# A change to a kernel

A Trainium2 kernel in raw Bass. Each change is traced through the code before it is run; then its result is given, and at the end why.

## The inputs

From the reference program:

~~~python
kernel_name = 'mk_decoder_postln_d1_seqx_r8_b4d205'
~~~

The reference program's inputs, by name, type and shape:

~~~text
x: float32 [32, 64, 128]
ctx_1024: float32 [32, 64, 128]
L0_attn_Wqkv: float32 [384, 128]
L0_attn_Wout: float32 [128, 128]
L0_xattn_Wq: float32 [128, 128]
L0_xattn_bq: float32 [128]
L0_xattn_Wk: float32 [128, 128]
L0_xattn_bk: float32 [128]
L0_xattn_Wv: float32 [128, 128]
L0_xattn_bv: float32 [128]
L0_xattn_Wo: float32 [128, 128]
L0_xattn_bo: float32 [128]
L0_ffn_Wr: float32 [128, 8]
L0_ffn_W1: float32 [8, 128, 512]
L0_ffn_b1: float32 [8, 512]
L0_ffn_W2: float32 [8, 512, 128]
L0_ffn_b2: float32 [8, 128]
~~~

## The kernel

This version passes the check below. Parts that the changes do not touch are left out, as marked.

~~~python
from contextlib import ExitStack
import concourse.bass as bass
from concourse import mybir
import numpy as np
F32 = mybir.dt.float32
ALU = mybir.AluOpType
ACT = mybir.ActivationFunctionType
AX = mybir.AxisListType
P = 128
BATCH, SEQ, D = 32, 64, 128
PAIRS = BATCH // 2
HEADS, DH = 16, 8
# ... lines 13 to 16 left out
E = 8
FF = 512
FJ = FF // P
TOPK = 2
CAP = int(SEQ / E * 1.25)
PSLOT = 2 * CAP
ESLOT = PAIRS * PSLOT
DSLOT = E * PSLOT
BSLOT = E * CAP
A, B = 0, 1
def need(eng, sem, count):
    if isinstance(count, int) and count <= 0:
        return
    eng.wait_ge(sem, count)
def capped(n):
    return min(n, PAIRS) if isinstance(n, int) else n
def peeled(eng, count, body, first=1):
    for m in range(first):
        body(m)
    with eng.Fori(first, count) as m:
        body(m)
# ... lines 38 to 47 left out
def decoder_kernel(nc, t_in, out):
    with ExitStack() as ctx:
        def sb(name, shape):
            return ctx.enter_context(nc.sbuf_tensor(name, shape, F32))
        def sem(name):
            return ctx.enter_context(nc.semaphore(name))
        def sem2(name):
            return [sem(name + "_self"), sem(name + "_cross")]
        xT = sb("xT", [P, PAIRS * P])
        cT = sb("cT", [P, PAIRS * P])
        xnat = sb("xnat", [P, PAIRS, D])
        x1b_all = sb("x1b_all", [P, PAIRS, D])
        x2_all = sb("x2_all", [P, PAIRS, D])
        logits = sb("logits", [P, PAIRS, E])
        ident = sb("ident", [P, P])
        hmask = sb("hmask", [P, 4, SEQ])
        before = sb("before", [P, P])
        rank = sb("rank", [P, E])
        slotno = sb("slotno", [P, PSLOT])
        wq = [sb("wq_self", [P, D]), sb("wq_cross", [P, D])]
        wk = [sb("wk_self", [P, D]), sb("wk_cross", [P, D])]
        wv = [sb("wv_self", [P, D]), sb("wv_cross", [P, D])]
        wo = [sb("wo_self", [P, D]), sb("wo_cross", [P, D])]
        ones_sel = sb("ones_sel", [P, 2, 32])
        bias = sb("bias", [P, 4])
        bo_row = sb("bo_row", [1, D])
        ones_row = sb("ones_row", [1, P])
        bv_cols = sb("bv_cols", [P, P])
        bo_all = sb("bo_all", [P, D])
        wr = sb("wr", [P, E])
        b1 = sb("b1", [P, E, FJ])
        b2 = sb("b2", [P, E])
# ... lines 80 to 82 left out
        QZ = [sb(f"QZ{n}", [P, 2, 4, SEQ]) for n in (A, B)]
        KM = [sb(f"KM{n}", [P, 2, 4, SEQ]) for n in (A, B)]
        VB = [sb(f"VB{n}", [P, 8, 96]) for n in (A, B)]
        MX = [sb(f"MX{n}", [P, 2, 8]) for n in (A, B)]
        PZ = [sb(f"PZ{n}", [P, 2, 8, SEQ]) for n in (A, B)]
# ... lines 88 to 91 left out
        R = [sb(f"R{n}", [P, D]) for n in (A, B)]
# ... lines 93 to 96 left out
        XN = [sb(f"XN{n}", [P, D]) for n in (A, B)]
        x2T = sb("x2T", [P, P])
        rmax = sb("rmax", [P, PAIRS])
        rz = sb("rz", [P, PAIRS, E])
        prob = sb("prob", [P, PAIRS, E])
        pick = [sb(f"pick{k}", [P, PAIRS, E]) for k in range(TOPK)]
        cand = sb("cand", [P, PAIRS, E])
# ... lines 104 to 118 stand in the diff
        S_bank = [bank[0], bank[1]]
        PT_bank = [bank[2], bank[3]]
        QV_bank = bank[4]
        K_bank = bank[5]
# ... lines 123 to 129 stand in the diff
        qv_done, k_done = sem2("qv_done"), sem2("k_done")
        qz_ready, vb_ready, km_ready = sem2("qz_ready"), sem2("vb_ready"), sem2("km_ready")
        s_done, mx_ready, z_ready, p_ready = sem2("s_done"), sem2("mx_ready"), sem2("z_ready"), sem2("p_ready")
        clip_go, clip_ready = [sem("clip_go0"), sem("clip_go1")], sem("clip_ready")
        t_done, pt_ready, pv_done = sem2("t_done"), sem2("pt_ready"), sem2("pv_done")
        den_ready, rec_ready, on_ready, y_done = sem("den_ready"), sem2("rec_ready"), sem2("on_ready"), sem2("y_done")
        r_ready, st_ready, mv_ready, ve_ready = sem2("r_ready"), sem2("st_ready"), sem2("mv_ready"), sem2("ve_ready")
        rs_ready, xn_ready, xt_done, xt_ready = sem2("rs_ready"), sem2("xn_ready"), sem2("xt_done"), sem2("xt_ready")
        x1b_ready, x2_kept, lg_done, lg_ready = sem("x1b_ready"), sem("x2_kept"), sem("lg_done"), sem("lg_ready")
# ... lines 139 to 158 stand in the diff
            def load(dst, name, s, view=None):
                src = t_in[name] if view is None else view
                sp.dma_start(dst, src).then_inc(s, 16)
                return 1
            half = PAIRS * P // 8
            n = load(xT[:, 0:half], "xT", first_in, t_in["xT"][:, 0:half])
            n += load(wq[A][:], "wq_self", first_in) + load(wk[A][:], "wk_self", first_in)
            n += load(wv[A][:], "wv_self", first_in) + load(hmask[:], "hmask", first_in)
            n += load(ident[:], "ident", first_in)
            assert n == FIRST
            n = load(wo[A][:], "wo_self", rest_in) + load(ones_sel[:], "ones_sel", rest_in) + load(xnat[:], "xnat", rest_in)
            n += load(xT[:, half:], "xT", rest_in, t_in["xT"][:, half:])
            n += load(cT[:], "cT", rest_in)
            for dst, name in ((wq[B], "wq_cross"), (wk[B], "wk_cross"), (wv[B], "wv_cross"), (wo[B], "wo_cross"),
                              (bias, "bias"), (bo_row, "bo_row"), (wr, "wr"), (b1, "b1"),
# ... lines 174 to 188 stand in the diff
                    sp.dma_start(out[bass.ds(2 * m + k, 1)].rearrange("o t c -> t (o c)"), res[k][:]).then_inc(out_done, 16)
            sp.wait_ge(out_done, 16 * PAIRS)
        @block.gpsimd
        def _(pool):
            for n in (A, B):
                nc.gpsimd.memset(QZ[n][:], 0.0)
                nc.gpsimd.memset(VB[n][:], 0.0)
# ... lines 196 to 203 stand in the diff
                nc.gpsimd.tensor_copy(xs[n][:], src.unsqueeze(2).broadcast_to([P, 2, 2, SEQ])).then_inc(xs_ready[n], 1)
            def power(n, u):
                need(pool, ve_ready[n], u + 1)
                nc.gpsimd.tensor_tensor(RS[n][:], VE[n][:], mhalf[:], ALU.pow).then_inc(rs_ready[n], 1)
            def clip(u, b):
                pool.wait_ge(zero_ready, 1)
# ... lines 210 to 212 left out
            def keep_x1(u):
                need(pool, xn_ready[A], u + 1)
                if isinstance(u, int):
                    pool.wait_ge(bo_ready, 1)
                nc.gpsimd.tensor_tensor(x1b_all[:, bass.ds(u, 1)].rearrange("p o c -> p (o c)"), XN[A][:],
                                        bo_all[:], ALU.add).then_inc(x1b_ready, 1)
            def keep_x2(u):
                need(pool, xn_ready[B], u + 1)
# ... lines 221 to 226 stand in the diff
                if u1 is not None:
                    clip(u1, 0)
# ... lines 229 to 234 stand in the diff
                    keep_x2(u3)
# ... lines 236 to 274 stand in the diff
                need(act, qv_done[n], u + 1)
                need(act, s_done[n], 2 * u)
                for g in range(4):
                    r = slice(32 * g, 32 * g + 32)
                    src = QV_bank[r, 0:P].rearrange("p (b q) -> p b q", b=2)
                    if n == A:
                        last = nc.scalar.activation(QZ[n][r, :, g], src, ACT.Copy)
                    else:
                        last = nc.scalar.activation(QZ[n][r, :, g], src, ACT.Identity, bias=bias[r, 0:1])
                last.then_inc(qz_ready[n], 1)
            def spread_values(n, u):
                need(act, pv_done[n], 2 * u)
                src = QV_bank[:, P:3 * P].rearrange("p (m g h d) -> p m g h d", g=2, h=2, d=DH)
                dst = VB[n][:].rearrange("p m (h j) -> p m h j", h=2)
                for hl in range(2):
                    r = slice(64 * hl, 64 * hl + 64)
                    last = nc.scalar.activation(dst[r, :, :, DH * hl:DH * hl + DH], src[r, :, :, hl], ACT.Copy)
                last.then_inc(vb_ready[n], 1)
# ... lines 293 to 296 left out
            def turned_probs(n, u, b):
                need(act, t_done[n], 2 * u + b + 1)
                need(act, pv_done[n], 2 * u + b - 1)
                nc.scalar.activation(PT[n][:, b].rearrange("p m q -> p (m q)"), PT_bank[n][:], ACT.Copy)\
                    .then_inc(pt_ready[n], 1)
            def turned_x(n, u):
                need(act, xt_done[n], u + 1)
                if n == A:
                    need(act, qv_done[B], u)
                    nc.scalar.activation(x1T[:].rearrange("p b q -> p (b q)"), Y_bank[:, P:2 * P], ACT.Copy)\
                        .then_inc(xt_ready[n], 1)
                else:
                    need(act, lg_done, u)
# ... lines 310 to 319 stand in the diff
                    exponentials(A, u1, 0)
                if u2 is not None:
# ... lines 322 to 327 stand in the diff
                if u1 is not None:
                    turned_probs(A, u1, 0)
                if u2 is not None:
# ... lines 331 to 357 stand in the diff
                    act.wait_ge(ye_done[k], m)
                nc.scalar.activation(HT[k][:, j], bank[j][:, 0:ESLOT], ACT.Relu,
                                     bias=b1[:, bass.ds(e, 1), j]).then_inc(h_ready_act, 1)
            def experts(m):
                for k in range(2):
                    e = 2 * m + k
                    for j in (0, 2):
                        hidden(e, k, j, m)
# ... lines 366 to 372 stand in the diff
                experts(m)
            def keep_turned(m):
                for k in range(2):
                    act.wait_ge(ygt_done[k], m + 1)
                    need(act, c_done[k], m)
                    nc.scalar.activation(yg[k][0:BSLOT].rearrange("p n c -> p (n c)"), bank[k][0:BSLOT, :], ACT.Copy)\
                        .then_inc(yg_ready[k], 1)
            peeled(act, PAIRS // 2, keep_turned)
        @block.tensor
        def _(pe):
            mm = nc.tensor.matmul
            def project(n, u):
                need(pe, xs_ready[n], u + 1)
                def bank_read(ready):
                    need(pe, ready[A], u if n == A else capped(u + 2))
                    need(pe, ready[B], u - 1 if n == A else u)
# ... lines 389 to 394 stand in the diff
                last.then_inc(qv_done[n], 1)
                bank_read(km_ready)
                mm(K_bank[:, 0:P], wk[n][:], xs[n][:, :, 0], start=True, stop=True).then_inc(k_done[n], 1)
            def scores(n, u, b):
                need(pe, qz_ready[n], u + 1)
                need(pe, km_ready[n], u + 1)
                need(pe, z_ready[n], 2 * u + b)
                for gp in range(2):
                    last = mm(S_bank[n][:, 256 * gp:256 * gp + 256], QZ[n][:, b, 2 * gp:2 * gp + 2], KM[n][:, b],
                              start=True, stop=True)
                last.then_inc(s_done[n], 1)
            def turn_probs(n, u, b):
                need(pe, clip_ready if n == A else p_ready[B], 2 * u + b + 1)
                need(pe, pt_ready[n], 2 * u + b)
                for m in range(4):
                    last = nc.tensor.transpose(PT_bank[n][:, P * m:P * m + P], PZ[n][:, b, 2 * m:2 * m + 2].rearrange("p h k -> p (h k)"), ident[:])
                last.then_inc(t_done[n], 1)
            def weigh_values(n, u, b):
                need(pe, pt_ready[n], 2 * u + b + 1)
                need(pe, vb_ready[n], u + 1)
                need(pe, on_ready[A], u if n == A else capped(u + 2))
                need(pe, on_ready[B], u - 1 if n == A else u)
                for col, sums in ((0, False), (P, True)):
                    for hp in range(2):
                        for g in range(4):
                            w = ones_sel[:, hp] if sums else VB[n][:, 4 * b + g, 32 * hp:32 * hp + 32]
                            q = SEQ * (g % 2)
                            last = mm(O_bank[32 * g:32 * g + 32, col + SEQ * b:col + SEQ * b + SEQ], w,
                                      PT[n][:, b, 2 * (g // 2) + hp, q:q + SEQ], start=(hp == 0), stop=(hp == 1))
# ... lines 424 to 555 stand in the diff
            def mask_keys(n, u):
                need(dve, k_done[n], u + 1)
                need(dve, s_done[n], 2 * u)
                src = K_bank[:, 0:P].rearrange("p (b k) -> p b k", b=2)
                if n == A:
                    V.tensor_tensor(KM[n][:], src.unsqueeze(2).broadcast_to([P, 2, 4, SEQ]), headed(hmask[:], 2), ALU.mult)\
                        .then_inc(km_ready[n], 1)
                else:
                    for b in range(2):
                        last = V.scalar_tensor_tensor(KM[n][:, b], headed(src[:, b], 4), bias[:, 1:2], hmask[:],
                                                      ALU.add, ALU.mult)
                    last.then_inc(km_ready[n], 1)
            def row_max(n, u, b):
                need(dve, s_done[n], 2 * u + b + 1)
                V.tensor_reduce(MX[n][:, b], S_bank[n][:].rearrange("p (h k) -> p h k", k=SEQ), AX.X, ALU.max)\
                    .then_inc(mx_ready[n], 1)
            def less_max(n, u, b):
                need(dve, mx_ready[n], 2 * u + b + 1)
                need(dve, t_done[n], 2 * u + b - 1)
                V.tensor_tensor(PZ[n][:, b], S_bank[n][:].rearrange("p (h k) -> p h k", k=SEQ),
                                MX[n][:, b].unsqueeze(2).broadcast_to([P, 8, SEQ]), ALU.subtract).then_inc(z_ready[n], 1)
            def normalise(n, u):
                need(dve, pv_done[n], 2 * u + 2)
                den = O_bank[:, P:2 * P]
                if n == A:
                    V.tensor_scalar(DEN[:], den, SOFTMAX_EPS, None, ALU.add).then_inc(den_ready, 1)
                    need(dve, den_ready, u + 1)
                    den = DEN[:]
                V.reciprocal(REC[n][:], den).then_inc(rec_ready[n], 1)
                need(dve, rec_ready[n], u + 1)
                need(dve, y_done[n], u)
                V.tensor_tensor(ON[n][:], O_bank[:, 0:P], REC[n][:], ALU.mult).then_inc(on_ready[n], 1)
            def residual(n, u):
                need(dve, y_done[n], u + 1)
                if n == A:
                    x = xnat[:, bass.ds(u, 1)]
                else:
                    need(dve, x1b_ready, u + 1)
                    x = x1b_all[:, bass.ds(u, 1)]
                V.tensor_tensor(R[n][:], Y_bank[:, 0:D], x.rearrange("p o c -> p (o c)"), ALU.add).then_inc(r_ready[n], 1)
                need(dve, r_ready[n], u + 1)
                V.bn_stats(ST[n][:], R[n][:]).then_inc(st_ready[n], 1)
                dve.wait_ge(rest_in, 16 * REST)
                need(dve, st_ready[n], u + 1)
                V.bn_aggr(MV[n][:], ST[n][:]).then_inc(mv_ready[n], 1)
                need(dve, mv_ready[n], u + 1)
                V.tensor_scalar(VE[n][:], MV[n][:, 1:2], LN_EPS, None, ALU.add).then_inc(ve_ready[n], 1)
            def layer_norm(n, u):
                need(dve, rs_ready[n], u + 1)
                need(dve, xt_done[n], u)
                need(dve, x1b_ready if n == A else x2_kept, u)
# ... lines 607 to 637 stand in the diff
                    mask_keys(A, u0)
                if u1 is not None:
                    residual(A, u1)
            pipeline(dve, iteration)
# ... lines 642 to 646 left out
            wide = lambda t: t[:].unsqueeze(2).broadcast_to([P, PAIRS, E])
            dve.wait_ge(lg_ready, PAIRS)
            then(V.tensor_reduce(rmax[:], logits[:], AX.X, ALU.max))
            V.tensor_tensor(rz[:], logits[:], wide(rmax), ALU.subtract).then_inc(rz_ready, 1)
            dve.wait_ge(rexp_ready, 1)
            then(V.tensor_reduce(rmax[:], prob[:], AX.X, ALU.add))
            then(V.reciprocal(rmax[:], rmax[:]))
            then(V.tensor_tensor(prob[:], prob[:], wide(rmax), ALU.mult))
            left = prob
            for k in range(TOPK):
                then(V.tensor_reduce(rmax[:], left[:], AX.X, ALU.max))
                then(V.tensor_tensor(cand[:], left[:], wide(rmax), ALU.is_equal))
                then(V.tensor_tensor(cand[:], cand[:], headed(rank[:], PAIRS), ALU.mult))
                then(V.tensor_reduce(rmax[:], cand[:], AX.X, ALU.max))
                then(V.tensor_tensor(pick[k][:], cand[:], wide(rmax), ALU.is_equal))
                if k == 0:
                    flat = lambda t: t[:].rearrange("p u e -> p (u e)")
                    then(V.scalar_tensor_tensor(flat(rz), flat(pick[0]), -2.0, flat(prob), ALU.mult, ALU.add))
# ... lines 665 to 684 stand in the diff
                    for j in (1, 3):
                        dve.wait_ge(h_done, FJ * e + j + 1)
                        if not isinstance(m, int) or m > 0:
                            dve.wait_ge(ye_done[k], m)
                        V.tensor_scalar(HT[k][:, j], bank[j][:, 0:ESLOT], b1[:, bass.ds(e, 1), j], 0.0, ALU.add, ALU.max)\
                            .then_inc(h_ready_dve, 1)
                    if k == 0 and (not isinstance(m, int) or m > 0):
# ... lines 692 to 698 stand in the diff
                experts(m)
            odd_result(E // 2 - 1)
            def sum_stats(k, m):
                dve.wait_ge(c_done[k], m + 1)
                need(dve, res_ready[k], m)
                V.tensor_tensor(R[k][:], bank[6 + k][:, 0:D], x2_all[:, bass.ds(2 * m + k, 1)].rearrange("p o c -> p (o c)"),
                                ALU.add).then_inc(fr_ready[k], 1)
                dve.wait_ge(fr_ready[k], m + 1)
                V.bn_stats(ST[k][:], R[k][:]).then_inc(fst[k], 1)
                dve.wait_ge(rest_in, 16 * REST)
                dve.wait_ge(fst[k], m + 1)
                V.bn_aggr(MV[k][:], ST[k][:]).then_inc(fmv[k], 1)
                dve.wait_ge(fmv[k], m + 1)
                V.tensor_scalar(VE[k][:], MV[k][:, 1:2], LN_EPS, None, ALU.add).then_inc(fve[k], 1)
            def finish(m):
                for k in range(2):
                    sum_stats(k, m)
                for k in range(2):
                    dve.wait_ge(frs[k], m + 1)
                    need(dve, out_done, 32 * m)
                    V.tensor_scalar(res[k][:], R[k][:], MV[k][:, 0:1], RS[k][:], ALU.subtract, ALU.mult)\
                        .then_inc(res_ready[k], 1)
            peeled(dve, PAIRS // 2, finish)
FIRST = 6
REST = 17
def kernel(x, ctx_1024, L0_attn_Wqkv, L0_attn_Wout, L0_xattn_Wq, L0_xattn_bq, L0_xattn_Wk, L0_xattn_bk, L0_xattn_Wv,
# ... lines 725 to 734 left out
    slot = np.where(batch[:, None, None] == np.arange(2)[None, :, None], np.arange(CAP)[None, None, :], -2)
    arrays = {
        "xT": c(x.reshape(PAIRS * P, D).T),
        "cT": c(ctx_1024.reshape(PAIRS * P, D).T),
        "xnat": c(x.reshape(PAIRS, P, D).transpose(1, 0, 2)),
        "wq_self": c(wqkv[:, 0:D]), "wk_self": c(wqkv[:, D:2 * D]), "wv_self": c(wqkv[:, 2 * D:3 * D]),
# ... lines 741 to 743 left out
        "bias": c(np.stack([np.asarray(b) for b in (L0_xattn_bq, L0_xattn_bk, L0_xattn_bv, L0_xattn_bo)], axis=1)),
        "bo_row": c(np.asarray(L0_xattn_bo)[None, :]),
        "wr": c(np.asarray(L0_ffn_Wr)),
        "w1": c(np.asarray(L0_ffn_W1)), "w2": c(np.asarray(L0_ffn_W2)),
        "b1": c(np.asarray(L0_ffn_b1).reshape(E, FJ, P).transpose(2, 0, 1)),
        "b2": c(np.asarray(L0_ffn_b2).T),
        "ident": np.eye(P, dtype=f),
        "hmask": c(np.broadcast_to((hh[:, None, None] == np.arange(4)[None, :, None]), (P, 4, SEQ)).astype(f)),
        "ones_sel": c(np.broadcast_to((np.arange(4)[None, None, :, None] == 2 * np.arange(2)[None, :, None, None]
                                       + batch[:, None, None, None]), (P, 2, 4, DH)).reshape(P, 2, 32).astype(f)),
        "before": ((tok[:, None] < tok[None, :]) & (batch[:, None] == batch[None, :])).astype(f),
        "rank": c(np.broadcast_to(E - np.arange(E), (P, E)).astype(f)),
# ... lines 756 to 758 left out
    t_in = {k: nc.dram_tensor(f"in_{k}", v.shape, F32, kind="ExternalInput").ap() for k, v in arrays.items()}
# ... lines 760 to 763 left out
~~~

## The check

Each version is built for the chip and then run in the instruction-level simulator with its race detector on. The run must end, and the outputs must be finite and agree with the reference within bounds. A version can fail by a data race, a semaphore race, a deadlock, NaN or inf, wrong values, a read of memory that it has not written, or a refusal by the build. The simulator fills memory that was never written with NaN and refuses most reads of bytes that still belong to an earlier tile. The race detector takes semaphore waits and drains, with what follows from them, as order. Queue order serves between TensorE's matmuls and transposes, except in the row-tile case below; on another engine it does not order a compute instruction's write after an earlier compute instruction's read, whatever the distance. It also counts as data races, when nothing orders them, two engines on one PSUM bank and 32-partition quadrant, reads included; two matmuls from different row tiles of one tiling mode into one bank and quadrant; and two Pool instructions in which different Q7 cores both read or both write the same 16 partitions, the cores being counted from each operand's start partition. A wait on an engine's compute instruction covers its earlier compute instructions. Most reads of SBUF or PSUM bytes last written under another tensor's name are refused, padding included.

## Change 1, to the kernel above

~~~diff
--- before.py
+++ after.py
@@ -104,15 +104,13 @@
         chosen = sb("chosen", [P, PAIRS, E])
         gate = sb("gate", [P, PAIRS, E])
         place = sb("place", [P, PAIRS, E])
-        disp = sb("disp", [P, PAIRS, E, PSLOT])
-        gdisp = sb("gdisp", [P, PAIRS, E, PSLOT])
-        x2s = [sb(f"x2s{n}", [P, D]) for n in range(2)]
+        disp = sb("disp", [P, PAIRS, 2, E, CAP])
+        gdisp = sb("gdisp", [P, PAIRS, 2, E, CAP])
         buf = sb("buf", [P, E, ESLOT])
-        yexp = sb("yexp", [P, E, ESLOT])
-        w1 = [sb(f"w1_{n}", [P, FF]) for n in range(2)]
-        w2 = [sb(f"w2_{n}", [P, FJ, D]) for n in range(2)]
+        yexp = sb("yexp", [P, 2 * PAIRS, E, CAP])
+        w1 = sb("w1", [P, E, FF])
+        w2 = sb("w2", [P, E, FJ, D])
         HT = [sb(f"HT{n}", [P, FJ, ESLOT]) for n in range(2)]
-        yg_in = [sb(f"yg_in{n}", [P, 4, BSLOT]) for n in range(2)]
         yg = [sb(f"yg{n}", [P, 4, P]) for n in range(2)]
         res = [sb(f"res{n}", [P, D]) for n in range(2)]
         bank = [ctx.enter_context(nc.psum_tensor(f"bank{n}", [P, 512], F32)) for n in range(8)]
@@ -123,7 +121,7 @@
         O_bank = bank[6]
         Y_bank = bank[7]
         first_in, rest_in, out_done = sem("first_in"), sem("rest_in"), sem("out_done")
-        w_in = [sem("w_in0"), sem("w_in1")]
+        w_in = sem("w_in")
         zero_ready, bv_ready = sem("zero_ready"), sem("bv_ready")
         bo_sum, bo_ready = sem("bo_sum"), sem("bo_ready")
         xs_ready = sem2("xs_ready")
@@ -139,20 +137,30 @@
         ye_done = [sem("ye_done0"), sem("ye_done1")]
         h_done, h_ready_act, h_ready_dve = sem("h_done"), sem("h_ready_act"), sem("h_ready_dve")
         y_ready = [sem("yexp_ready0"), sem("yexp_ready1")]
-        x2s_ready = [sem("x2s_ready0"), sem("x2s_ready1")]
         d_done = [sem("d_done0"), sem("d_done1")]
         buf_ready = [sem("buf_ready0"), sem("buf_ready1")]
-        ygin_ready = [sem("ygin_ready0"), sem("ygin_ready1")]
         ygt_done = [sem("ygt_done0"), sem("ygt_done1")]
         yg_ready = [sem("yg_ready0"), sem("yg_ready1")]
         c_done = [sem("c_done0"), sem("c_done1")]
         fr_ready, fst, fmv = [sem("fr0"), sem("fr1")], [sem("fst0"), sem("fst1")], [sem("fmv0"), sem("fmv1")]
         fve, frs, res_ready = [sem("fve0"), sem("fve1")], [sem("frs0"), sem("frs1")], [sem("res0"), sem("res1")]
         router, rz_ready, rexp_ready = sem("router"), sem("rz_ready"), sem("rexp_ready")
-        chosen_ready, pos_done, disp_ready, gdisp_ready = sem("chosen_ready"), sem("pos_done"), sem("disp_ready"), sem("gdisp_ready")
+        chosen_ready, pos_done, gate_ready, disp_ready, gdisp_ready = sem("chosen_ready"), sem("pos_done"), sem("gate_ready"), sem("disp_ready"), sem("gdisp_ready")
         def headed(ap, n):
             return ap.unsqueeze(1).broadcast_to([ap.shape[0], n, *ap.shape[1:]])
         xt_view = [t[:, :].rearrange("p (u b k) -> p u b k", b=2, k=SEQ) for t in (xT, cT)]
+        def by_slot(t):
+            return t[:].unsqueeze(3).broadcast_to([P, PAIRS, E, CAP])
+        def slots_of(u):
+            v = buf[:].rearrange("p e (u b s) -> p u e b s", b=2, s=CAP)
+            return v[:, bass.ds(u, 1)].rearrange("p o e b s -> p (o e) b s")
+        def dispatched(ps):
+            return ps[:, 0:DSLOT].rearrange("p (b e s) -> p e b s", b=2, s=CAP)
+        def expert_result(e):
+            v = yexp[:].rearrange("p n e s -> p e n s")
+            return v[:, bass.ds(e, 1)].rearrange("p o n s -> p (o n) s")
+        def result(ps):
+            return ps[:, 0:ESLOT].rearrange("p (n s) -> p n s", s=CAP)
         block = ctx.enter_context(nc.Block())
         @block.sync
         def _(sp):
@@ -174,15 +182,8 @@
                               (b2, "b2"), (before, "before"), (rank, "rank"), (slotno, "slotno")):
                 n += load(dst[:], name, rest_in)
             assert n == REST
-            def weights(e, k):
-                sp.dma_start(w1[k][:], t_in["w1"][bass.ds(e, 1)].rearrange("o c f -> c (o f)")).then_inc(w_in[k], 16)
-                sp.dma_start(w2[k][:], t_in["w2"][bass.ds(e, 1)].rearrange("o (j p) c -> p (o j) c", p=P)).then_inc(w_in[k], 16)
-            weights(0, 0)
-            weights(1, 1)
-            with sp.Fori(1, E // 2) as m:
-                for k in range(2):
-                    sp.wait_ge(ye_done[k], m)
-                    weights(2 * m + k, k)
+            sp.dma_start(w1[:], t_in["w1"].rearrange("e c f -> c e f")).then_inc(w_in, 16)
+            sp.dma_start(w2[:], t_in["w2"].rearrange("e (j p) c -> p e j c", p=P)).then_inc(w_in, 16)
             with sp.Fori(0, PAIRS // 2) as m:
                 for k in range(2):
                     sp.wait_ge(res_ready[k], m + 1)
@@ -196,8 +197,6 @@
             nc.gpsimd.memset(mhalf[:], -0.5)
             nc.gpsimd.memset(ones_row[:], 1.0).then_inc(zero_ready, 1)
             pool.wait_ge(zero_ready, 1)
-            pool.wait_ge(rest_in, 16 * REST)
-            nc.gpsimd.tensor_copy(bv_cols[:], bias[:, 2:3].broadcast_to([P, P])).then_inc(bv_ready, 1)
             def stage(n, u):
                 need(pool, k_done[n], u)
                 src = xt_view[n][:, bass.ds(u, 1)].rearrange("p o b k -> p (o b) k")
@@ -221,6 +220,9 @@
                 nc.gpsimd.tensor_copy(x2_all[:, bass.ds(u, 1)].rearrange("p o c -> p (o c)"), XN[B][:])\
                     .then_inc(x2_kept, 1)
             def iteration(u0, u1, u2, u3):
+                if isinstance(u1, int) and u1 == 0:
+                    pool.wait_ge(rest_in, 16 * REST)
+                    nc.gpsimd.tensor_copy(bv_cols[:], bias[:, 2:3].broadcast_to([P, P])).then_inc(bv_ready, 1)
                 if u2 is not None:
                     stage(B, u2)
                     keep_x1(u2)
@@ -229,6 +231,8 @@
                     clip(u1, 1)
                 if u3 is not None:
                     power(B, u3)
+                if isinstance(u0, int) and u0 == 0:
+                    pool.wait_ge(first_in, 16 * FIRST)
                 if u0 is not None:
                     stage(A, u0)
                 if u3 is not None:
@@ -236,39 +240,16 @@
                 if u1 is not None:
                     power(A, u1)
             pipeline(pool, iteration)
-            pool.wait_ge(x2_kept, PAIRS)
-            def copy_x2(p, k):
-                nc.gpsimd.tensor_copy(x2s[k][:], x2_all[:, bass.ds(p, 1)].rearrange("p o c -> p (o c)"))\
-                    .then_inc(x2s_ready[k], 1)
-            for k in range(2):
-                copy_x2(k, k)
-            with pool.Fori(1, PAIRS // 2) as m:
-                for k in range(2):
-                    pool.wait_ge(d_done[k], m)
-                    copy_x2(2 * m + k, k)
-            pool.wait_ge(gdisp_ready, 1)
-            for k in range(2):
-                pool.wait_ge(y_ready[k], E // 2)
-            yv = yexp[:].rearrange("p e (u b s) -> p u b e s", b=2, s=CAP)
-            gv = gdisp[:].rearrange("p u e (b s) -> p u b e s", b=2)
-            def copy_yg(p, k):
-                d = yg_in[k][:].rearrange("p n (e s) -> p n e s", s=CAP)
-                for b in range(2):
-                    nc.gpsimd.tensor_copy(d[:, b], yv[:, bass.ds(p, 1), b].rearrange("p o e s -> p (o e) s"))
-                    last = nc.gpsimd.tensor_copy(d[:, 2 + b], gv[:, bass.ds(p, 1), b].rearrange("p o e s -> p (o e) s"))
-                last.then_inc(ygin_ready[k], 1)
+            pool.wait_ge(gate_ready, 1)
+            pool.wait_ge(disp_ready, 2)
+            for b in range(2):
+                nc.gpsimd.tensor_tensor(gdisp[:, :, b], disp[:, :, b], by_slot(gate), ALU.mult).then_inc(gdisp_ready, 1)
             def final_power(k, m):
                 pool.wait_ge(fve[k], m + 1)
                 nc.gpsimd.tensor_tensor(RS[k][:], VE[k][:], mhalf[:], ALU.pow).then_inc(frs[k], 1)
-            for k in range(2):
-                copy_yg(k, k)
-            with pool.Fori(1, PAIRS // 2) as m:
+            with pool.Fori(0, PAIRS // 2) as m:
                 for k in range(2):
-                    pool.wait_ge(ygt_done[k], m)
-                    copy_yg(2 * m + k, k)
-                    final_power(k, m - 1)
-            for k in range(2):
-                final_power(k, PAIRS // 2 - 1)
+                    final_power(k, m)
         @block.scalar
         def _(act):
             def spread_queries(n, u):
@@ -310,10 +291,9 @@
                     nc.scalar.activation(x2T[:], Y_bank[:, P:2 * P], ACT.Copy).then_inc(xt_ready[n], 1)
             def keep_logits(u):
                 need(act, lg_done, u + 1)
-                nc.scalar.activation(logits[:, bass.ds(u, 1)].rearrange("p o e -> p (o e)"), Y_bank[:, 2 * P:2 * P + E],
+                nc.scalar.activation(logits[:, bass.ds(u, 1)].rearrange("p o e -> p (o e)"), QV_bank[:, 3 * P:3 * P + E],
                                      ACT.Copy).then_inc(lg_ready, 1)
             act.wait_ge(first_in, 16 * FIRST)
-            act.wait_ge(rest_in, 16 * REST)
             act.wait_ge(zero_ready, 1)
             def iteration(u0, u1, u2, u3):
                 if u1 is not None:
@@ -322,6 +302,8 @@
                     turned_x(A, u2)
                 if u1 is not None:
                     exponentials(A, u1, 1)
+                if isinstance(u2, int) and u2 == 0:
+                    act.wait_ge(rest_in, 16 * REST)
                 if u2 is not None:
                     spread_queries(B, u2)
                     spread_values(B, u2)
@@ -331,27 +313,24 @@
                     exponentials(B, u2, 0)
                 if u1 is not None:
                     turned_probs(A, u1, 1)
-                if u3 is not None:
-                    turned_x(B, u3)
                 if u2 is not None:
                     exponentials(B, u2, 1)
                 if u0 is not None:
                     spread_queries(A, u0)
                     spread_values(A, u0)
+                if u3 is not None:
+                    turned_x(B, u3)
                 if u2 is not None:
                     turned_probs(B, u2, 0)
+                    turned_probs(B, u2, 1)
                 if u3 is not None:
                     keep_logits(u3)
-                if u2 is not None:
-                    turned_probs(B, u2, 1)
             pipeline(act, iteration)
             act.wait_ge(rz_ready, 1)
             nc.scalar.activation(prob[:], rz[:], ACT.Exp).then_inc(rexp_ready, 1)
-            bufv = buf[:].rearrange("p e (u s) -> p u e s", s=PSLOT)
             with act.Fori(0, PAIRS // 2) as m:
                 act.wait_ge(d_done[0], m + 1)
-                nc.scalar.activation(bufv[:, bass.ds(2 * m, 1)].rearrange("p o e s -> p (o e) s"),
-                                     bank[0][:, 0:DSLOT].rearrange("p (e s) -> p e s", s=PSLOT), ACT.Copy).then_inc(buf_ready[0], 1)
+                nc.scalar.activation(slots_of(2 * m), dispatched(bank[0]), ACT.Copy).then_inc(buf_ready[0], 1)
             def hidden(e, k, j, m):
                 act.wait_ge(h_done, FJ * e + j + 1)
                 if not isinstance(m, int) or m > 0:
@@ -366,7 +345,7 @@
                     if k == 0:
                         continue
                     act.wait_ge(ye_done[0], m + 1)
-                    nc.scalar.activation(yexp[:, bass.ds(2 * m, 1)].rearrange("p o s -> p (o s)"), bank[4][:, 0:ESLOT],
+                    nc.scalar.activation(expert_result(2 * m), result(bank[4]),
                                          ACT.Identity, bias=b2[:, bass.ds(2 * m, 1)]).then_inc(y_ready[0], 1)
             experts(0)
             with act.Fori(1, E // 2) as m:
@@ -389,6 +368,7 @@
                 if n == B:
                     need(pe, xt_ready[A], u + 1)
                 bank_read(vb_ready)
+                need(pe, lg_ready, u - 3 if n == A else u - 1)
                 mm(QV_bank[:, 0:P], wq[n][:], xs[A][:, :, 0] if n == A else x1T[:], start=True, stop=True)
                 for b in range(2):
                     last = mm(QV_bank[:, P * (b + 1):P * (b + 2)], xs[n][:, b], wv[n][:], start=True, stop=True)
@@ -424,132 +404,119 @@
                 last.then_inc(pv_done[n], 1)
             def project_out(n, u):
                 need(pe, on_ready[n], u + 1)
-                if n == A:
-                    need(pe, lg_ready, u - 1)
-                    need(pe, xt_ready[A], u)
-                else:
-                    need(pe, xt_ready[A], capped(u + 2))
-                    need(pe, lg_ready, u)
+                need(pe, xt_ready[A], u if n == A else capped(u + 2))
+                need(pe, xt_ready[B], u - 1 if n == A else u)
                 mm(Y_bank[:, 0:D], ON[n][:], wo[n][:], start=True, stop=True).then_inc(y_done[n], 1)
             def turn_x(n, u):
                 need(pe, xn_ready[n], u + 1)
                 nc.tensor.transpose(Y_bank[:, P:2 * P], XN[n][:], ident[:]).then_inc(xt_done[n], 1)
             def route(u):
                 need(pe, xt_ready[B], u + 1)
-                mm(Y_bank[:, 2 * P:2 * P + E], x2T[:], wr[:], start=True, stop=True).then_inc(lg_done, 1)
+                need(pe, vb_ready[A], capped(u + 4))
+                need(pe, vb_ready[B], capped(u + 2))
+                mm(QV_bank[:, 3 * P:3 * P + E], x2T[:], wr[:], start=True, stop=True).then_inc(lg_done, 1)
             pe.wait_ge(first_in, 16 * FIRST)
-            def iteration(u0, u1, u2, u3):
-                if u1 is not None:
-                    scores(A, u1, 0)
-                if u3 is not None:
-                    weigh_values(B, u3, 0)
-                if u2 is not None:
-                    turn_x(A, u2)
-                if u1 is not None:
-                    scores(A, u1, 1)
-                if u3 is not None:
-                    weigh_values(B, u3, 1)
-                if u2 is not None:
-                    project(B, u2)
-                if u1 is not None:
-                    turn_probs(A, u1, 0)
-                if u3 is not None:
-                    project_out(B, u3)
-                if u2 is not None:
-                    scores(B, u2, 0)
-                if u1 is not None:
-                    turn_probs(A, u1, 1)
-                    weigh_values(A, u1, 0)
-                if u3 is not None:
-                    turn_x(B, u3)
-                if u2 is not None:
-                    scores(B, u2, 1)
-                if u1 is not None:
-                    weigh_values(A, u1, 1)
-                if u0 is not None:
-                    project(A, u0)
-                if u2 is not None:
-                    turn_probs(B, u2, 0)
-                if u3 is not None:
-                    route(u3)
-                if u1 is not None:
-                    project_out(A, u1)
-                if u2 is not None:
-                    turn_probs(B, u2, 1)
             def bias_out():
                 pe.wait_ge(rest_in, 16 * REST)
                 pe.wait_ge(bv_ready, 1)
                 pe.wait_ge(zero_ready, 1)
                 mm(Y_bank[:, 3 * P:4 * P], bv_cols[:], wo[B][:], start=True, stop=False)
                 mm(Y_bank[:, 3 * P:4 * P], ones_row[:], bo_row[:], start=False, stop=True).then_inc(bo_sum, 1)
-            pe.wait_ge(zero_ready, 1)
-            bias_out()
-            pe.wait_ge(bo_ready, 1)
+            def iteration(u0, u1, u2, u3):
+                if isinstance(u1, int) and u1 == 0:
+                    bias_out()
+                    pe.wait_ge(bo_ready, 1)
+                if u1 is not None:
+                    scores(A, u1, 0)
+                if u3 is not None:
+                    weigh_values(B, u3, 0)
+                if u2 is not None:
+                    turn_x(A, u2)
+                if u1 is not None:
+                    scores(A, u1, 1)
+                if u3 is not None:
+                    weigh_values(B, u3, 1)
+                if u2 is not None:
+                    project(B, u2)
+                if u1 is not None:
+                    turn_probs(A, u1, 0)
+                if u2 is not None:
+                    scores(B, u2, 0)
+                if u1 is not None:
+                    turn_probs(A, u1, 1)
+                if u3 is not None:
+                    project_out(B, u3)
+                if u1 is not None:
+                    weigh_values(A, u1, 0)
+                if u2 is not None:
+                    scores(B, u2, 1)
+                if u1 is not None:
+                    weigh_values(A, u1, 1)
+                if u0 is not None:
+                    project(A, u0)
+                if u3 is not None:
+                    turn_x(B, u3)
+                if u2 is not None:
+                    turn_probs(B, u2, 0)
+                if u1 is not None:
+                    project_out(A, u1)
+                if u2 is not None:
+                    turn_probs(B, u2, 1)
+                if u3 is not None:
+                    route(u3)
             pipeline(pe, iteration)
             pe.wait_ge(chosen_ready, 1)
             mm(bank[6][:, 0:PAIRS * E], before[:], chosen[:].rearrange("p u e -> p (u e)"), start=True, stop=True)\
                 .then_inc(pos_done, 1)
-            pe.wait_ge(disp_ready, 1)
-            def dispatch(m):
-                for k in range(2):
-                    need(pe, x2s_ready[k], m + 1)
-                    need(pe, buf_ready[k], m)
-                    mm(bank[k][:, 0:DSLOT], x2s[k][:], disp[:, bass.ds(2 * m + k, 1)].rearrange("p o e s -> p (o e s)"),
-                       start=True, stop=True).then_inc(d_done[k], 1)
-            peeled(pe, PAIRS // 2, dispatch)
+            pe.wait_ge(disp_ready, 2)
+            pe.wait_ge(x2_kept, PAIRS)
+            for p in range(PAIRS):
+                need(pe, buf_ready[p % 2], p // 2)
+                mm(bank[p % 2][:, 0:DSLOT], x2_all[:, p], disp[:, p].rearrange("p b e s -> p (b e s)"),
+                   start=True, stop=True).then_inc(d_done[p % 2], 1)
             for k in range(2):
                 pe.wait_ge(buf_ready[k], PAIRS // 2)
-            def up(e, k, m):
-                pe.wait_ge(w_in[k], 32 * m + 32)
+            pe.wait_ge(w_in, 32)
+            def up(e):
                 for j in range(FJ):
-                    if not (isinstance(e, int) and e == 0):
-                        pe.wait_ge(h_ready_act if j % 2 == 0 else h_ready_dve, 2 * e + (j // 2 + 1) - 2)
-                    mm(bank[j][:, 0:ESLOT], w1[k][:, P * j:P * j + P], buf[:, bass.ds(e, 1)].rearrange("p o s -> p (o s)"),
-                       start=True, stop=True).then_inc(h_done, 1)
-            def down(e, k, m):
+                    need(pe, h_ready_act if j % 2 == 0 else h_ready_dve, 2 * (e - 1) + j // 2 + 1)
+                    mm(bank[j][:, 0:ESLOT], w1[:, e, P * j:P * j + P], buf[:, e], start=True, stop=True)\
+                        .then_inc(h_done, 1)
+            def down(e):
                 pe.wait_ge(h_ready_act, 2 * e + 2)
                 pe.wait_ge(h_ready_dve, 2 * e + 2)
-                if not (isinstance(m, int) and m == 0):
-                    pe.wait_ge(y_ready[k], m)
+                need(pe, y_ready[e % 2], e // 2)
                 for j in range(FJ):
-                    last = mm(bank[4 + k][:, 0:ESLOT], w2[k][:, j], HT[k][:, j], start=(j == 0), stop=(j == FJ - 1))
-                last.then_inc(ye_done[k], 1)
-            up(0, 0, 0)
-            up(1, 1, 0)
-            down(0, 0, 0)
-            def two_experts(m):
-                up(2 * m, 0, m)
-                down(2 * m - 1, 1, m - 1)
-                up(2 * m + 1, 1, m)
-                down(2 * m, 0, m)
-            two_experts(1)
-            with pe.Fori(2, E // 2) as m:
-                two_experts(m)
-            down(E - 1, 1, E // 2 - 1)
-            def turn_pair(k, m):
-                pe.wait_ge(ygin_ready[k], m + 1)
-                if not (isinstance(m, int) and m == 0):
-                    pe.wait_ge(yg_ready[k], m)
-                for n in range(4):
-                    last = nc.tensor.transpose(bank[k][0:BSLOT, P * n:P * n + P], yg_in[k][:, n], ident[:])
+                    last = mm(bank[4 + e % 2][:, 0:ESLOT], w2[:, e, j], HT[e % 2][:, j], start=(j == 0), stop=(j == FJ - 1))
+                last.then_inc(ye_done[e % 2], 1)
+            up(0)
+            for e in range(1, E):
+                up(e)
+                down(e - 1)
+            down(E - 1)
+            pe.wait_ge(gdisp_ready, 2)
+            for k in range(2):
+                pe.wait_ge(y_ready[k], E // 2)
+            def turn_pair(p):
+                k = p % 2
+                need(pe, yg_ready[k], p // 2)
+                for b in range(2):
+                    nc.tensor.transpose(bank[k][0:BSLOT, P * b:P * b + P], yexp[:, 2 * p + b].rearrange("p e s -> p (e s)"), ident[:])
+                    last = nc.tensor.transpose(bank[k][0:BSLOT, P * (2 + b):P * (3 + b)],
+                                               gdisp[:, p, b].rearrange("p e s -> p (e s)"), ident[:])
                 last.then_inc(ygt_done[k], 1)
-            def combine(k, m):
-                pe.wait_ge(yg_ready[k], m + 1)
-                need(pe, fr_ready[k], m)
+            def combine(p):
+                k = p % 2
+                pe.wait_ge(yg_ready[k], p // 2 + 1)
+                need(pe, fr_ready[k], p // 2)
                 for b in range(2):
                     last = mm(bank[6 + k][:, 0:D], yg[k][0:BSLOT, 2 + b], yg[k][0:BSLOT, b], start=(b == 0), stop=(b == 1))
                 last.then_inc(c_done[k], 1)
-            for k in range(2):
-                turn_pair(k, 0)
-            def pairs(m):
-                for k in range(2):
-                    combine(k, m - 1)
-                    turn_pair(k, m)
-            pairs(1)
-            with pe.Fori(2, PAIRS // 2) as m:
-                pairs(m)
-            for k in range(2):
-                combine(k, PAIRS // 2 - 1)
+            turn_pair(0)
+            for p in range(1, PAIRS):
+                turn_pair(p)
+                combine(p - 1)
+            combine(PAIRS - 1)
         @block.vector
         def _(dve):
             V = nc.vector
@@ -607,31 +574,32 @@
                 V.tensor_scalar(XN[n][:], R[n][:], MV[n][:, 0:1], RS[n][:], ALU.subtract, ALU.mult)\
                     .then_inc(xn_ready[n], 1)
             dve.wait_ge(first_in, 16 * FIRST)
-            dve.wait_ge(bo_sum, 1)
-            V.tensor_copy(bo_all[:], Y_bank[:, 3 * P:4 * P]).then_inc(bo_ready, 1)
             def iteration(u0, u1, u2, u3):
+                if isinstance(u1, int) and u1 == 0:
+                    dve.wait_ge(bo_sum, 1)
+                    V.tensor_copy(bo_all[:], Y_bank[:, 3 * P:4 * P]).then_inc(bo_ready, 1)
                 if u1 is not None:
                     row_max(A, u1, 0)
+                if u2 is not None:
+                    layer_norm(A, u2)
+                if u1 is not None:
                     less_max(A, u1, 0)
-                if u2 is not None:
-                    layer_norm(A, u2)
-                if u1 is not None:
                     row_max(A, u1, 1)
                     less_max(A, u1, 1)
+                if u2 is not None:
+                    mask_keys(B, u2)
                 if u3 is not None:
                     normalise(B, u3)
-                if u2 is not None:
-                    mask_keys(B, u2)
-                if u3 is not None:
-                    residual(B, u3)
                 if u2 is not None:
                     row_max(B, u2, 0)
                     less_max(B, u2, 0)
                 if u3 is not None:
-                    layer_norm(B, u3)
+                    residual(B, u3)
                 if u2 is not None:
                     row_max(B, u2, 1)
                     less_max(B, u2, 1)
+                if u3 is not None:
+                    layer_norm(B, u3)
                 if u1 is not None:
                     normalise(A, u1)
                 if u0 is not None:
@@ -665,20 +633,16 @@
                     left = rz
             V.tensor_tensor(chosen[:], pick[0][:], pick[1][:], ALU.add).then_inc(chosen_ready, 1)
             dve.wait_ge(chosen_ready, 1)
-            V.tensor_tensor(gate[:], prob[:], chosen[:], ALU.mult)
+            V.tensor_tensor(gate[:], prob[:], chosen[:], ALU.mult).then_inc(gate_ready, 1)
             dve.wait_ge(pos_done, 1)
             then(V.scalar_tensor_tensor(flat(place), bank[6][:, 0:PAIRS * E], 1.0, flat(chosen), ALU.add, ALU.mult))
             then(V.tensor_scalar(place[:], place[:], -1.0, None, ALU.add))
-            V.tensor_tensor(disp[:].rearrange("p u e s -> p (u e) s"), headed(slotno[:], PAIRS * E),
-                            flat(place).unsqueeze(2).broadcast_to([P, PAIRS * E, PSLOT]), ALU.is_equal).then_inc(disp_ready, 1)
-            dve.wait_ge(disp_ready, 1)
-            bufv = buf[:].rearrange("p e (u s) -> p u e s", s=PSLOT)
+            for b in range(2):
+                V.tensor_tensor(disp[:, :, b], slotno[:, CAP * b:CAP * b + CAP].unsqueeze(1).unsqueeze(1).broadcast_to([P, PAIRS, E, CAP]),
+                                by_slot(place), ALU.is_equal).then_inc(disp_ready, 1)
             with dve.Fori(0, PAIRS // 2) as m:
                 dve.wait_ge(d_done[1], m + 1)
-                V.tensor_copy(bufv[:, bass.ds(2 * m + 1, 1)].rearrange("p o e s -> p (o e) s"),
-                              bank[1][:, 0:DSLOT].rearrange("p (e s) -> p e s", s=PSLOT)).then_inc(buf_ready[1], 1)
-            V.tensor_tensor(gdisp[:].rearrange("p u e s -> p (u e) s"), disp[:].rearrange("p u e s -> p (u e) s"),
-                            flat(gate).unsqueeze(2).broadcast_to([P, PAIRS * E, PSLOT]), ALU.mult).then_inc(gdisp_ready, 1)
+                V.tensor_copy(slots_of(2 * m + 1), dispatched(bank[1])).then_inc(buf_ready[1], 1)
             def experts(m):
                 for k in range(2):
                     e = 2 * m + k
@@ -692,7 +656,7 @@
                         odd_result(m - 1)
             def odd_result(m):
                 dve.wait_ge(ye_done[1], m + 1)
-                V.tensor_scalar(yexp[:, bass.ds(2 * m + 1, 1)].rearrange("p o s -> p (o s)"), bank[5][:, 0:ESLOT],
+                V.tensor_scalar(expert_result(2 * m + 1), result(bank[5]),
                                 b2[:, bass.ds(2 * m + 1, 1)], None, ALU.add).then_inc(y_ready[1], 1)
             experts(0)
             with dve.Fori(1, E // 2) as m:
~~~

### Trace

1. The diff in order.
 - Buffers: `disp`/`gdisp` become [P,16,2,8,10]; `yexp` becomes [P,32,8,10]; `w1`/`w2` hold all experts; `x2s` and `yg_in` are gone.
 - Semaphores: `w_in` is single, `gate_ready` is new, `x2s_ready`/`ygin_ready` are gone. View helpers are added.
 - Sync: two whole-weight DMAs. Pool: `rest_in` wait and `bv_cols` move to u1==0, a `first_in` wait at u0==0, `gdisp` now on Pool, copies removed.
 - ACT: `rest_in` wait moves to u2==0; logits are read from `QV_bank[:, 3P:3P+E]`; `turned_x(B)` and `keep_logits` move later.
 - PE: new waits in `project`, `project_out` and `route`; `bias_out` at u1==0; order changed; tail unrolled.
 - DVE: order changed, `disp` in two halves, new output views.

2. Space. CAP=10, PSLOT=20, ESLOT=320, DSLOT=160, BSLOT=80. Weights go from 8192 to 32768 bytes per partition; `x2s` (1024) and `yg_in` (2560) leave. Net growth is about 21 KB. The printed tensors plus plausible sizes for the hidden ones come to about 180 KB, against roughly 208 KiB usable.

3. Start-up loads. `half` is 256 columns, so `first_in` covers pairs 0 and 1. Does Pool read xT beyond that early? `stage(A,0)` follows `pool.wait_ge(first_in, 16 * FIRST)`; `stage(A,1)` is in iteration 1 and `stage(A,2)` in iteration 2, both after the `rest_in` wait at u1==0. PE at iteration 0 uses only wq, wk, wv of A. `wo[A]` and `ones_sel` come after `bias_out`, which waits `rest_in`. ACT first needs `bias` in `spread_queries(B,0)`, directly after its new wait. DVE reads `xnat` after `y_done`, which follows PE's `rest_in` wait. The body of `pipeline` is left out; u1==0 and u2==0 are assumed to arrive as Python ints, as the drain-in form suggests.

4. `bias_out` at iteration 1: before it PE has written only QV and K banks. Pool supplies `bv_ready` at its own iteration 1 start, after `stage(A,0)`. DVE has only `mask_keys(A,0)` in front of its `bo_sum` wait, and that needs `k_done[A]`, already issued. PE waits `bo_ready` before going on, so the DVE read of Y_bank meets no PE write. No cycle.

5. Does the logit column in QV_bank collide with ACT? In iteration t, u0=t, u2=t-2, u3=t-3. `route(u3)` waits `vb_ready[A]` ≥ u3+4 = t+1 and `vb_ready[B]` ≥ u3+2 = t-1; these are exactly `spread_values(A,t)` and `spread_values(B,t-2)`, and the query reads precede them on ACT. At u3=13 the first count is capped(17)=16, all there are. In iteration t+1, `project(B,t-1)` waits `lg_ready` ≥ t-2 = u3+1, the read of `route(t-3)`. `project(A,t+1)` waits the same t-2. First use: t=4 waits 1. The column range 384 to 391 fits the 512 floats and all groups are one-shot, so cleared bits cost nothing.

6. Y_bank, in PE order: `turn_x(A,u2)`, `project_out(B,u3)`, `turn_x(B,u3)`, `project_out(A,u1)`.
 - `turn_x(A)` has `xn_ready[A]`, hence `residual(A)` done; the last ACT read was awaited by the previous `project_out(A)`.
 - `project_out(B)` waits `xt_ready[A]` ≥ u3+2 = u2+1.
 - `turn_x(B)` has `xn_ready[B]`, after `residual(B)`.
 - `project_out(A)` waits `xt_ready[A]` ≥ t-1 and `xt_ready[B]` ≥ u1-1 = t-2 = u3+1.
 Every reader is closed before the next write, and ACT and DVE reads never meet either.

7. Is there a wait cycle in the new order? Middle trip t:
 - DVE `layer_norm(A,u2)` needs `rs_ready[A]` from Pool's previous trip, then lets PE `turn_x(A)` go. `scores(A,u1,1)` needs `less_max(A,u1,0)`, which follows on DVE.
 - `mask_keys(B,u2)` now stands before `normalise(B,u3)`. It needs `project(B,u2)`, which needs `weigh_values(B,u3,*)`, `xt_ready[A]` and staged data, none from `normalise(B,u3)`.
 - `project_out(B,u3)` needs `turn_probs(A,u1,1)` issued, so Pool `clip(u1,1)` and ACT `turned_probs(A,u1,0)`. Neither needs `residual(B)`.
 - `project(A,u0)` needs Pool `stage(A,u0)` after `power(B,u3)`, after `residual(B,u3)`, after the earlier `project_out(B)`.
 - ACT `turned_x(B,u3)` sits behind `spread_values(A,u0)`; PE issues `project(A,u0)` before `turn_x(B)`.
 - `project_out(A,u1)` then has its `xt_ready[B]`; `turn_probs(B,u2,1)` needs ACT `turned_probs(B,u2,0)`, which needs the earlier turn.
 - `route(u3)` is last and `keep_logits` is last on ACT.
 The order runs through.

8. Same-engine overwrites after the reorder. `residual(B,u3)` writes R[B] read by `layer_norm(B,u3-1)`: y_done[B] follows PE's `turn_x(B,u3-1)`, which waited `xn_ready[B]`. MX[A] at `row_max(u,b)`: `s_done` follows `scores`, which waited `z_ready` ≥ 2u+b. x2T: ACT waits `lg_done` ≥ u. All three rest on waits, not on queue distance.

9. Dispatch. The two `disp` halves use slotno columns 0:10 and 10:20, with three free dims per operand (16,8,10), the same rank as `mask_keys(A)`. PE waits `disp_ready` ≥ 2 and `x2_kept` ≥ 16. p=0,1 skip; p=2 waits `buf_ready[0]` ≥ 1; p=15 waits `buf_ready[1]` ≥ 7. PSUM order is (b e s), and `dispatched` reads p e b s into `slots_of`, e stride 320, u stride 20, b stride 10. These agree. ACT handles bank 0, DVE bank 1.

10. Experts. `w_in` ≥ 32 is the full sum of two DMAs, so no partial count can meet it. `up(0)` counts are -1 and 0 and skip; `up(1)` waits 1,1,2,2; `up(7)` waits 13,13,14,14. PE order up(2m), down(2m-1), up(2m+1), down(2m) suits ACT's `ye_done[0]` wait and DVE's `odd_result(m-1)`. HT[0] for e=2 is held by `ye_done[0]` ≥ 1. `down(2)` waits `y_ready[0]` ≥ 1 before bank 4 is overwritten.

11. Do the gate product and yexp layout agree? Pool waits `gate_ready` and `disp_ready` ≥ 2, reads SBUF only, and PE waits `gdisp_ready` ≥ 2. `expert_result(e)` writes [32,10] with stride 80, matching `result`'s (n s), n=2u+b. `yexp[:, 2p+b]` is contiguous 80 in (e s), as is `gdisp[:, p, b]`; their transposes fill the four 128-column blocks in the order `combine` reads. The other batch's tokens have slot -2, so their gates are 0.

12. Tail. Order turn0, turn1, combine0, turn2, combine1. Turning p=2 waits `yg_ready[0]` ≥ 1; ACT's second copy waits `c_done[0]` ≥ 1, which is combine0, already issued. combine2 waits `fr_ready[0]` ≥ 1. Banks 0 and 1 were last read before `y_ready[k]` reached 4. Pool `final_power(k,m)` waits `fve[k]` ≥ m+1 and DVE waits `frs[k]`; VE and RS rewrites lie beyond those waits.

13. Weighing: no fault is found. The riskiest access is `route` writing into QV_bank beside ACT's reads, closed by the two `vb_ready` waits and the `lg_ready` wait in `project`. What remains is risk in the unseen `pipeline` and in builder limits on the new views. The forecast is a pass.

Verdict before the run: it passes the check (chance of passing: 87 in 100).

### Result

The version passed the check.

## Why change 1 passed

A near version failed with a data race:

~~~text
RaceCondition: Single-core race (core 0)
READ(xT) without proper synchronization with prior op WRITE(xT) that updates first_in to 16, but this READ only waited on first_in >= 0. The prior op is SDMA packets on HWDGE queue of SP (qSPDynamicHW) engines 0,1,2,3,4,5,6,7,8,9,10,11,12,13,14,15 (#0 on engine 0).
Prior Instruction I-52 :  SP DMACopy out=[dt.float32@xT_set:[[2048, 128], [1, 256]]] in=[dt.float32@in_xT_set:[[2048, 128], [1, 256]]] queue=qSPDynamicHW mode=Copy oob_is_err=True cce_op=AluOpType.bypass single_packet=False ant_dge_precooked=True  update:S[first_in]+=16
[cut]
~~~

From that version to this one:

~~~diff
--- before.py
+++ after.py
@@ -232,4 +232,6 @@
                 if u3 is not None:
                     power(B, u3)
+                if isinstance(u0, int) and u0 == 0:
+                    pool.wait_ge(first_in, 16 * FIRST)
                 if u0 is not None:
                     stage(A, u0)
~~~

The easiest place to break is Pool's first read of `xT`. Before the change, `pool.wait_ge(rest_in, 16 * REST)` stood ahead of every `stage`. Those loads are issued later on the same SP queue, and the Trainium skill's DMA page says a semaphore increment lands only after every earlier write from that SDMA engine, so that wait likely covered the first `xT` load too. The change moves it to the trip where `u1 == 0`, after `stage(A, 0)`. Neither `zero_ready` nor the k_done wait of `stage` at u=0, a count of 0, covers the load.

The added `pool.wait_ge(first_in, 16 * FIRST)` closes this. Six loads share `first_in`, the 256-column part of `xT` among them, so 96 is their full sum and no partial mixture reaches it. `stage(A, 0)` and `stage(A, 1)` read only columns 0 to 255. `stage(A, 2)` comes after the `rest_in` wait.

The near version lacks exactly that wait. Its message names the `xT` write I-52 and a read that "only waited on first_in >= 0". The reader is not named and is likely the Pool copy in `stage(A, 0)`. The deciding rule, that a consumer must come behind a wait that covers the full DMA count, comes from the skill page; the message shows the checker enforcing it. A chip was not run.

The trace in hindsight. The forecast was right. Step 3 decided it: it asked which columns of `xT` Pool reads early and closed `stage(A,0)` with `pool.wait_ge(first_in, 16 * FIRST)`, the line whose absence gave the race. Step 13 ranked `route` on QV_bank as riskier, and its closing waits do hold on recount. Steps 3 and 7 rested on the left-out body of `pipeline`, and step 2 on guessed sizes of hidden tensors. The pass settles the doubts about space, wait cycles and the builder's acceptance of the new views.

To carry over. When a broad DMA wait is moved later on an engine, list that engine's reads that now come before it, and check that each is still ordered behind its own load in full, for example by a wait for the full count of that load's semaphore.
